# A change to a kernel

A Trainium2 kernel in Tile for eight cores. Each change is traced through the code before it is run; then its result is given, and at the end why.

## The inputs

From the reference program:

~~~python
kernel_name = 'mk_adj_ffn_d2_adj_r2_b25ad5'
~~~

The reference program's inputs, by name, type and shape, before any split over the cores:

~~~text
x: bfloat16 [4096, 128]
adj: bfloat16 [4096, 4096]
L0_gnn_spatial_x: bfloat16 [4096, 128]
L0_gnn_W_f: bfloat16 [128, 128]
L0_gnn_b_f: bfloat16 [128]
L0_gnn_W_s: bfloat16 [128, 128]
L0_gnn_b_s: bfloat16 [128]
L0_gnn_W_att: bfloat16 [256, 1]
L0_gnn_b_att: bfloat16 [1]
L0_ffn_U_i: bfloat16 [128, 128]
L0_ffn_V_i: bfloat16 [128, 128]
L0_ffn_b_i: bfloat16 [128]
L0_ffn_U_f: bfloat16 [128, 128]
L0_ffn_V_f: bfloat16 [128, 128]
L0_ffn_b_f: bfloat16 [128]
L0_ffn_U_c: bfloat16 [128, 128]
L0_ffn_V_c: bfloat16 [128, 128]
L0_ffn_b_c: bfloat16 [128]
L0_ffn_U_o: bfloat16 [128, 128]
L0_ffn_V_o: bfloat16 [128, 128]
L0_ffn_b_o: bfloat16 [128]
L1_gnn_Wqkv: bfloat16 [128, 384]
L1_gnn_bqkv: bfloat16 [384]
L1_gnn_Wout: bfloat16 [128, 128]
L1_gnn_bout: bfloat16 [128]
L1_gnn_graph_bias: bfloat16 [1, 1, 1]
L1_ffn_Wg: bfloat16 [128, 8]
L1_ffn_bg: bfloat16 [8]
L1_ffn_bias: bfloat16 [8]
L1_ffn_W1: bfloat16 [8, 128, 256]
L1_ffn_b1: bfloat16 [8, 256]
L1_ffn_W2: bfloat16 [8, 256, 128]
L1_ffn_b2: bfloat16 [8, 128]
~~~

## The kernel

This version passes the check below. Parts that the changes do not touch are left out, as marked.

~~~python
import contextlib
from concourse import mybir
import concourse.bass as bass
from concourse import masks
ALL = ("core_a", "core_b", "hbm")
F32 = mybir.dt.float32
BF16 = mybir.dt.bfloat16
AF = mybir.ActivationFunctionType
ALU = mybir.AluOpType
ET = mybir.EngineType
NCORE = 8
N = 4096
D = 128
R = N // NCORE
T = R // 128
KT = N // 128
HD = 32
NE = 8
# ... lines 19 to 24 stand in the diff
    return {
        "x": (ALL, None),
        "adj": (ALL, None),
        "L0_gnn_spatial_x": (ALL, None),
    }
def kernel(tc, ins, outs):
    nc = tc.nc
    groups = [list(range(NCORE))]
    out = outs[0][:]
    x_d, adj_d, sp_d = ins["x"][:], ins["adj"][:], ins["L0_gnn_spatial_x"][:]
    st = contextlib.ExitStack()
    with st:
        const = st.enter_context(tc.sbuf_pool(name="const", bufs=1))
        big = st.enter_context(tc.sbuf_pool(name="big", bufs=1))
        work = st.enter_context(tc.sbuf_pool(name="work", bufs=1))
        s0 = tc.sbuf_pool(name="s0", bufs=1)
        s0p = s0.__enter__()
        pid_v = nc.vector.partition_id()
        HC0 = 2048
        A = [[s0p.tile([128, HC0], BF16, name=f"A{t}_{j}") for j in range(2)] for t in range(T)]
        xz = [s0p.tile([128, T, D], BF16, name=f"xz{c}") for c in range(2)]
# ... lines 46 to 49 left out
        for j in range(2):
            nc.sync.dma_start(out=A[0][j][:], in_=adj_d[0:128, j * HC0:(j + 1) * HC0])
        for c, src in enumerate((x_d, sp_d)):
            nc.scalar.dma_start(out=xz[c][:], in_=src.rearrange("(t p) f -> p t f", p=128))
        Wfs = const.tile([128, 2, D], BF16, name="Wfs")
        for c, n in enumerate(("L0_gnn_W_f", "L0_gnn_W_s")):
            nc.scalar.dma_start(out=Wfs[:, c, :], in_=ins[n][:])
        for t in range(1, T):
            for j in range(2):
                nc.sync.dma_start(out=A[t][j][:], in_=adj_d[t * 128:(t + 1) * 128, j * HC0:(j + 1) * HC0])
        rows = const.tile([8, D], BF16, name="rows")
        nc.sync.dma_start(out=rows[0:1, :], in_=ins["L0_gnn_b_f"][:].unsqueeze(0))
        nc.sync.dma_start(out=rows[1:2, :], in_=ins["L0_gnn_b_s"][:].unsqueeze(0))
        nc.sync.dma_start(out=rows[2:5, :], in_=ins["L1_gnn_bqkv"][:].rearrange("(c f) -> c f", c=3))
        nc.sync.dma_start(out=rows[5:6, :], in_=ins["L1_gnn_bout"][:].unsqueeze(0))
        nc.sync.dma_start(out=rows[6:8, :], in_=ins["L0_gnn_W_att"][:].rearrange("(c p) o -> c (p o)", p=128))
        sc = const.tile([128, 2], BF16, name="sc")
        nc.sync.dma_start(out=sc[:, 0:1], in_=ins["L0_gnn_b_att"][:].unsqueeze(0).to_broadcast([128, 1]))
        nc.sync.dma_start(out=sc[:, 1:2], in_=ins["L1_gnn_graph_bias"][:].rearrange("a b c -> a (b c)").to_broadcast([128, 1]))
        Ug = const.tile([128, 3, D], BF16, name="Ug")
        Vg = const.tile([128, 3, D], BF16, name="Vg")
        brow = const.tile([1, 3, D], BF16, name="brow")
        for gi, g in enumerate(("i", "c", "o")):
            nc.sync.dma_start(out=Ug[:, gi, :], in_=ins[f"L0_ffn_U_{g}"][:])
            nc.sync.dma_start(out=Vg[:, gi, :], in_=ins[f"L0_ffn_V_{g}"][:])
            nc.sync.dma_start(out=brow[:, gi, :], in_=ins[f"L0_ffn_b_{g}"][:].unsqueeze(0))
        Wqkv = cload(nc.sync, "Wqkv", [128, 3 * D], ins["L1_gnn_Wqkv"][:])
        Wout = cload(nc.sync, "Wout", [128, D], ins["L1_gnn_Wout"][:])
        W1 = cload(nc.sync, "W1", [128, NE, 256], ins["L1_ffn_W1"][:].rearrange("e d h -> d e h"))
        W2 = cload(nc.sync, "W2", [128, NE, 2, D], ins["L1_ffn_W2"][:].rearrange("e (p c) d -> p e c d", c=2))
        b1r = cload(nc.sync, "b1r", [NE, 256], ins["L1_ffn_b1"][:])
        b2 = cload(nc.sync, "b2", [NE, D], ins["L1_ffn_b2"][:])
        Wg = cload(nc.sync, "Wg", [128, NE], ins["L1_ffn_Wg"][:])
        bgr = const.tile([1, 2, NE], BF16, name="bgr")
        nc.sync.dma_start(out=bgr[:, 0, :], in_=ins["L1_ffn_bg"][:].unsqueeze(0))
        nc.sync.dma_start(out=bgr[:, 1, :], in_=ins["L1_ffn_bias"][:].unsqueeze(0))
        identf = const.tile([128, 128], F32, name="identf")
        masks.make_identity(nc, identf[:])
        ident = const.tile([128, 128], BF16, name="ident")
        nc.vector.tensor_copy(ident[:], identf[:])
        onesb = const.tile([128, 128], BF16, name="onesb")
        nc.vector.memset(onesb[:], 1.0)
        epsd = const.tile([128, 2], F32, name="epsd")
        nc.vector.memset(epsd[:, 0:1], 1e-9)
        nc.vector.memset(epsd[:, 1:2], 1e-5)
        nc.scalar.preload_act_table_set(LNEXP)
        onesf = const.tile([128, 128], F32, name="onesf")
        nc.vector.memset(onesf[:], 1.0)
        avgb = const.tile([128, 128], BF16, name="avgb")
        nc.vector.memset(avgb[:], 1.0 / D)
        cenf = const.tile([128, 128], F32, name="cenf")
        nc.vector.tensor_scalar(cenf[:], identf[:], -1.0 / D, None, op0=ALU.add)
        cenb = const.tile([128, 128], BF16, name="cenb")
        nc.vector.tensor_copy(cenb[:], cenf[:])
        cenh = const.tile([128, 128], BF16, name="cenh")
        nc.vector.tensor_scalar(cenh[:], cenf[:], 0.5, None, op0=ALU.mult)
        AT = big.tile([128, KT, R], BF16, name="AT")
        E = [big.tile([128, 4, R], BF16, name=f"E{g}") for g in range(KT // 4)]
        x1T = big.tile([128, R], F32, name="x1T")
        xTb = big.tile([128, R], BF16, name="xTb")
        halo_in = big.tile([128, 8, W], BF16, name="halo_in")
        xe = big.tile([128, W + R], BF16, name="xe")
        vmask = const.tile([1, 9, W], BF16, name="vmask")
# ... lines 113 to 118 stand in the diff
            for t in range(T):
                nc.vector.bn_stats(st6[:, t, :], xz[0][:, t, :])
                nc.vector.bn_aggr(mv[:, t, :], st6[:, t, :])
            lnv = work.tile([128, T], F32, name="lnv")
            nc.scalar.activation(lnv[:], mv[:, :, 1], AF.Ln, bias=epsd[:, 1:2])
            rs0 = work.tile([128, T], F32, name="rs0")
            nc.scalar.activation(rs0[:], lnv[:], AF.Exp, scale=-0.5)
            xn0 = s0p.tile([128, T, D], BF16, name="xn0")
            for t in range(T):
                nc.vector.tensor_scalar(xn0[:, t, :], xz[0][:, t, :], mv[:, t, 0:1], rs0[:, t:t + 1],
                                        op0=ALU.subtract, op1=ALU.mult)
            zw_ps = []
            for c, src in enumerate((xn0, xz[1])):
                tp = pst.tile([128, 2 * R], BF16, name="tp")
                for t in range(T):
                    nc.tensor.transpose(tp[:, t * 128:(t + 1) * 128], src[:, t, :], ident[:])
                srcT = s0p.tile([128, R], BF16, name=f"srcT{c}")
                nc.scalar.copy(srcT[:], tp[:, 0:R])
                zp = ps.tile([128, T, D], F32, name=f"zw{c}")
# ... lines 138 to 140 left out
            tp = pst.tile([128, 2 * R], BF16, name="tp")
            for t in range(T):
                nc.tensor.transpose(tp[:, t * 128:(t + 1) * 128], xz[0][:, t, :], ident[:])
            nc.scalar.copy(xTb[:], tp[:, 0:R])
            deg_ps = ps.tile([128, T], F32, name="deg_ps")
            for t in range(T):
                for g in range(KT // 8):
                    tp = pst.tile([128, 2 * R], BF16, name="tp")
                    for i in range(8):
                        k = g * 8 + i
                        nc.tensor.transpose(tp[:, i * 128:(i + 1) * 128],
                                            A[t][k // 16][:, (k % 16) * 128:(k % 16 + 1) * 128], ident[:])
                    dst = AT[:, g * 8:(g + 1) * 8, t * 128:(t + 1) * 128]
                    src = tp.rearrange("p (k q) -> p k q", k=8)
                    if g % 2 == 0:
                        nc.vector.tensor_copy(dst, src)
                    else:
                        nc.scalar.copy(dst, src)
# ... lines 159 to 166 stand in the diff
            zall = [s0p.tile([128, NCORE, T, D], BF16, name=f"zall{c}") for c in range(2)]
            for c in range(2):
                nc.vector.tensor_tensor(z[c][:], zw_ps[c][:], dinv[:].unsqueeze(2).to_broadcast([128, T, D]), op=ALU.mult)
            with tc.collective(replica_groups=groups, shared_outs=[zall[0][:], zall[1][:]], sems=2) as cc:
                for c in range(2):
                    inc = cc.remote_dma_broadcast_einops(zall[c].rearrange("p r t f -> p r (t f)"), z[c].rearrange("p t f -> p (t f)"),
                                                         remote_sem=cc.sems[c], repeat="R p f -> S p R f")
                    cc.wait_inc(cc.sems[c], inc, acquire=[zall[c][:]])
            c_ps = ps.tile([128, 8], F32, name="deg_ps")
            rowsf = const.tile([8, D], F32, name="rowsf")
            nc.vector.tensor_copy(rowsf[:], rows[:])
            nc.tensor.transpose(c_ps[:], rowsf[:], identf[0:8, 0:8])
            nc.vector.tensor_copy(cols[:], c_ps[:])
            wattb = const.tile([128, 2, 128], BF16, name="wattb")
            for c in range(2):
                nc.vector.tensor_scalar(wattb[:, c, :], onesf[:], cols[:, 6 + c:7 + c], None, op0=ALU.mult)
            scf = const.tile([128, 2], F32, name="scf")
            nc.vector.tensor_copy(scf[:], sc[:])
            hba = const.tile([128, 1], F32, name="hba")
            nc.vector.tensor_scalar(hba[:], sc[:, 0:1], 0.5, None, op0=ALU.mult)
            Us = const.tile([128, 3, D], BF16, name="Us")
            Vs = const.tile([128, 3, D], BF16, name="Vs")
            bs = const.tile([1, 3, D], BF16, name="bs")
            for gi, su in enumerate((0.5, 1.0, 0.5)):
                nc.vector.tensor_scalar(Us[:, gi, :], Ug[:, gi, :], su, None, op0=ALU.mult)
                nc.vector.tensor_scalar(Vs[:, gi, :], Vg[:, gi, :], su * 0.5, None, op0=ALU.mult)
                nc.vector.tensor_scalar(bs[:, gi, :], brow[:, gi, :], su, None, op0=ALU.mult)
# ... lines 194 to 196 left out
            nc.vector.tensor_copy(vrow[:, 0:W], vmask.rearrange("o r w -> o (r w)")[:, bass.ds(pid_v * W, W)])
            nc.vector.memset(halo[:, 0, :], 0.0)
            b1 = const.tile([128, 2, NE], F32, name="b1")
            b1f = const.tile([NE, 256], F32, name="b1f")
            nc.vector.tensor_copy(b1f[:], b1r[:])
            b1_ps = ps.tile([128, 2, NE], F32, name="deg_ps")
            for c in range(2):
                nc.tensor.transpose(b1_ps[:, c, :], b1f[:, c::2], identf[0:8, 0:8])
            nc.vector.tensor_copy(b1[:], b1_ps[:])
            bgs = const.tile([1, NE], F32, name="bgs")
            nc.vector.tensor_add(bgs[:], bgr[:, 0, :], bgr[:, 1, :])
            Wgf = const.tile([128, NE], F32, name="Wgf")
            nc.vector.tensor_copy(Wgf[:], Wg[:])
            dg = work.tile([128, T, 128], F32, name="dg")
            nc.vector.tensor_tensor(dg[:], identf[:].unsqueeze(1).to_broadcast([128, T, 128]),
                                    dinv[:].unsqueeze(2).to_broadcast([128, T, 128]), op=ALU.mult)
            db_ps = ps.tile([128, R], F32, name="deg_ps")
            nc.tensor.matmul(db_ps[:], onesf[:], dg.rearrange("p t q -> p (t q)"), start=True, stop=True)
            dbc = work.tile([128, R], F32, name="dbc")
            nc.scalar.copy(dbc[:], db_ps[:])
            m_ps = [ps.tile([128, R], F32, name=f"m{c}") for c in range(2)]
            H = [work.tile([128, R], BF16, name=f"H{c}") for c in range(2)]
            with tc.manual_schedule(engines={ET.PE, ET.DVE, ET.Activation}):
                a_ps = ps.tile([128, R], F32, name="zw0")
                xc_ps = ps.tile([128, R], F32, name="zw1")
                nc.scalar.preload_act_table_set(EXPTANH)
                for c in range(2):
                    for k in range(KT):
                        nc.tensor.matmul(m_ps[c][:], zall[c][:, k // T, k % T, :], AT[:, k, :],
                                         start=(k == 0), stop=(k == KT - 1))
                    if c == 0:
                        nc.tensor.matmul(xc_ps[:], cenb[:], xTb[:], start=True, stop=False)
                    if c == 1:
                        nc.tensor.matmul(a_ps[:], wattb[:, 0, :], H[0][:], start=True, stop=False)
                        nc.tensor.matmul(xc_ps[:], cenh[:], H[0][:], start=False, stop=False)
                    m = work.tile([128, R], BF16, name=f"msg{c}")
                    nc.vector.tensor_mul(m[:], m_ps[c][:], dbc[:])
                    nc.vector.tensor_scalar(H[c][:], m[:], cols[:, c:c + 1], 0.0, op0=ALU.add, op1=ALU.max)
                nc.tensor.matmul(a_ps[:], wattb[:, 1, :], H[1][:], start=False, stop=True)
                nc.tensor.matmul(xc_ps[:], cenh[:], H[1][:], start=False, stop=False)
                ta = work.tile([128, R], BF16, name="ta")
                nc.scalar.activation(ta[:], a_ps[:], AF.Tanh, scale=0.5, bias=hba[:])
                nc.scalar.preload_act_table_set(LNEXP)
                df = work.tile([128, R], BF16, name="df")
                nc.vector.tensor_sub(df[:], H[0][:], H[1][:])
                sm = work.tile([128, R], F32, name="sm")
                nc.vector.tensor_add(sm[:], H[0][:], H[1][:])
                t2 = work.tile([128, R], BF16, name="t2")
                nc.vector.tensor_mul(t2[:], df[:], ta[:])
# ... lines 246 to 264 stand in the diff
        late = st.enter_context(tc.sbuf_pool(name="late", bufs=1))
# ... lines 266 to 275 stand in the diff
            nc.vector.tensor_copy(halo[:, 1:, :], halo_in[:])
            nc.vector.tensor_copy(xe[:, 0:W], halo.rearrange("p r w -> p (r w)")[:, bass.ds(pid_v * W, W)])
            xc2 = ps1.tile([128, R], F32, name="xc2")
            def preload(s):
                g_ig = ps.tile([128, 2, B], F32, name="g_ig")
                g_o = ps.tile([128, B], F32, name="g_o")
                sl = slice(s, s + (B - 1) * L + 1, L)
                tgt = (g_ig[:, 0, :], g_ig[:, 1, :], g_o[:])
                for gi in range(3):
                    nc.tensor.matmul(tgt[gi], Us[:, gi, :], xe[:, sl], start=(gi != 1), stop=False, skip_group_check=True)
                for gi in range(3):
                    nc.tensor.matmul(tgt[gi], bs[:, gi, :], vrow[:, sl], start=False, stop=(s == 0), skip_group_check=True)
                return g_ig, g_o, tgt
            nxt = preload(0)
            Hp = HC = None
            for s in range(W + L):
                g_ig, g_o, tgt = nxt
                if s > 0:
                    for gi in range(3):
                        nc.tensor.matmul(tgt[gi], Vs[:, gi, :], Hp, start=False, stop=True, skip_group_check=True)
                if s + 1 < W + L:
                    nxt = preload(s + 1)
                if s == 1:
                    nc.tensor.matmul(xc2[:], cenf[:], x1T[:], start=True, stop=False, skip_group_check=True)
                tg = rec.tile([128, 2, B], F32, name="tg")
                nc.scalar.activation(tg[:], g_ig[:], AF.Tanh)
                to = rec.tile([128, B], F32, name="to")
                nc.scalar.activation(to[:], g_o[:], AF.Tanh)
                C = ps1.tile([128, B], F32, name="C")
                if s > 0:
                    u = rec.tile([128, B], F32, name="u")
                    nc.vector.scalar_tensor_tensor(u[:], tg[:, 0, :], 1.0, tg[:, 1, :], op0=ALU.add, op1=ALU.mult)
                    nc.vector.tensor_add(C[:], u[:], HC[:])
                else:
# ... lines 310 to 321 stand in the diff
                    nc.scalar.activation(ex[:], AT[:, k, :], AF.Exp, scale=scf[:, 1:2])
                    mk = rec.tile([128, R], BF16, name="mk")
                    nc.gpsimd.tensor_scalar(mk[:], AT[:, k, :], 0.0, 0.0, op0=ALU.is_equal, op1=ALU.is_equal)
                    nc.vector.tensor_mul(E[k // 4][:, k % 4, :], ex[:], mk[:])
                if s == W + L - 2:
                    nc.scalar.preload_act_table_set(EXPTANH)
            nc.scalar.preload_act_table_set(LNEXP)
# ... lines 329 to 339 stand in the diff
        attn = big.tile([128, R], BF16, name="attn")
        Wc = const.tile([128, D], BF16, name="Wc")
        cbo = const.tile([128, 1], F32, name="cbo")
# ... lines 343 to 363 stand in the diff
                    s_ps = ps.tile([128, 2, R], F32, name="s_ps")
                    for i in range(2):
                        h = hp * 2 + i
                        nc.tensor.matmul(s_ps[:, i, :], KTt[k // T][h * HD:(h + 1) * HD, (k % T) * 128:(k % T + 1) * 128],
# ... lines 368 to 374 stand in the diff
                for hp in range(2):
                    p = pp.tile([128, 2, R], BF16, name="p")
                    nc.scalar.activation(p[:], cur[hp][:], AF.Exp)
                    pm = pp.tile([128, 2, R], BF16, name="pm")
# ... lines 379 to 385 stand in the diff
                    hs = slice(h * HD, (h + 1) * HD)
                    nc.tensor.matmul(num[hs, :], Vt[k // T][:, k % T, hs], pms[h // 2][:, h % 2, :], start=(k == 0), stop=(k == KT - 1), skip_group_check=True)
# ... lines 388 to 476 stand in the diff
        nc.sync.dma_start(out=out.rearrange("(r t p) f -> p r t f", r=NCORE, p=128), in_=o_all.rearrange("p r (t f) -> p r t f", t=T))
~~~

## The check

Each version is built for the chip and then run in the instruction-level simulator with its race detector on. The run must end, and the outputs must be finite and agree with the reference within bounds. A version can fail by a data race, a semaphore race, a deadlock, NaN or inf, wrong values, a read of memory that it has not written, or a refusal by the build. The simulator fills memory that was never written with NaN and refuses most reads of bytes that still belong to an earlier tile. Tile gives a tile its slot at its first write; tiles of one tag take their slots in the order in which the code first writes them, while other ready work may be reordered; a deadlock over slots is found when the kernel is built. The race detector takes semaphore waits and drains, with what follows from them, as order. Queue order serves between TensorE's matmuls and transposes, except in the row-tile case below; on another engine it does not order a compute instruction's write after an earlier compute instruction's read, whatever the distance. It also counts as data races, when nothing orders them, two engines on one PSUM bank and 32-partition quadrant, reads included; two matmuls from different row tiles of one tiling mode into one bank and quadrant; and two Pool instructions in which different Q7 cores both read or both write the same 16 partitions, the cores being counted from each operand's start partition. A wait on an engine's compute instruction covers its earlier compute instructions. Most reads of SBUF or PSUM bytes last written under another tensor's name are refused, padding included.

## Change 1, to the kernel above

~~~diff
--- before.py
+++ after.py
@@ -19,6 +19,11 @@
 L = 8
 B = R // L
 W = 28
+TOL = 2.0 ** -8
+MW = 520
+I32 = mybir.dt.int32
+BL = 32
+FORCE = False
 LNEXP = "natural_log_exp_and_others"
 EXPTANH = "exp_and_others"
 def input_shard_spec():
@@ -113,6 +118,19 @@
         vrow = const.tile([1, W + R], BF16, name="vrow")
         halo = big.tile([128, 9, W], BF16, name="halo")
         cols = const.tile([128, 8], F32, name="cols")
+        def layer_norm_tail(xc, v_ps, outs_, bias=0.0):
+            sq = work.tile([128, R], BF16, name="sq")
+            nc.scalar.activation(sq[:], xc, AF.Square, bias=bias)
+            nc.tensor.matmul(v_ps, avgb[:], sq[:], start=True, stop=True)
+            lv = work.tile([128, R], F32, name="lv")
+            nc.scalar.activation(lv[:], v_ps, AF.Ln, bias=epsd[:, 1:2])
+            rstd = work.tile([128, R], F32, name="rstd")
+            nc.scalar.activation(rstd[:], lv[:], AF.Exp, scale=-0.5)
+            for o in outs_:
+                if isinstance(bias, float):
+                    nc.vector.tensor_mul(o, xc, rstd[:])
+                else:
+                    nc.vector.scalar_tensor_tensor(o, xc, bias, rstd[:], op0=ALU.add, op1=ALU.mult)
         with tc.psum_pool(name="ps0t", bufs=3) as pst, tc.psum_pool(name="ps0", bufs=1) as ps:
             st6 = work.tile([128, T, 6], F32, name="st6")
             mv = work.tile([128, T, 2], F32, name="mv")
@@ -159,8 +177,10 @@
                 for k in range(KT):
                     nc.tensor.matmul(deg_ps[:, t:t + 1], AT[:, k, t * 128:(t + 1) * 128], onesb[:, 0:1],
                                      start=(k == 0), stop=(k == KT - 1))
+            degs = work.tile([128, T], F32, name="degs")
             lnd = work.tile([128, T], F32, name="lnd")
             nc.scalar.activation(lnd[:], deg_ps[:], AF.Ln, bias=epsd[:, 0:1])
+            nc.vector.tensor_copy(degs[:], deg_ps[:])
             dinv = work.tile([128, T], F32, name="dinv")
             nc.scalar.activation(dinv[:], lnd[:], AF.Exp, scale=-0.5)
             z = [s0p.tile([128, T, D], BF16, name=f"z{c}") for c in range(2)]
@@ -246,19 +266,6 @@
                 nc.tensor.matmul(xc_ps[:], cenh[:], t2[:], start=False, stop=True)
                 nc.vector.tensor_add(sm[:], sm[:], t2[:])
                 nc.vector.scalar_tensor_tensor(x1T[:], sm[:], 0.5, xTb[:], op0=ALU.mult, op1=ALU.add)
-                def layer_norm_tail(xc, v_ps, outs_, bias=0.0):
-                    sq = work.tile([128, R], BF16, name="sq")
-                    nc.scalar.activation(sq[:], xc, AF.Square, bias=bias)
-                    nc.tensor.matmul(v_ps, avgb[:], sq[:], start=True, stop=True)
-                    lv = work.tile([128, R], F32, name="lv")
-                    nc.scalar.activation(lv[:], v_ps, AF.Ln, bias=epsd[:, 1:2])
-                    rstd = work.tile([128, R], F32, name="rstd")
-                    nc.scalar.activation(rstd[:], lv[:], AF.Exp, scale=-0.5)
-                    for o in outs_:
-                        if isinstance(bias, float):
-                            nc.vector.tensor_mul(o, xc, rstd[:])
-                        else:
-                            nc.vector.scalar_tensor_tensor(o, xc, bias, rstd[:], op0=ALU.add, op1=ALU.mult)
                 layer_norm_tail(xc_ps[:], a_ps[:], [xe[:, W:]])
                 nc.scalar.preload_act_table_set(EXPTANH)
         s0.__exit__(None, None, None)
@@ -266,10 +273,19 @@
         with tc.collective(replica_groups=groups, shared_outs=[halo_in[:]], sems=1) as cc:
             inc = cc.remote_dma_broadcast_einops(halo_in[:], xe[:, R:R + W], remote_sem=cc.sems[0], repeat="R p f -> S p R f")
             cc.wait_inc(cc.sems[0], inc, acquire=[halo_in[:]])
+        x1a = late.tile([128, NCORE, R], F32, name="x1a")
+        with tc.collective(replica_groups=groups, shared_outs=[x1a[:]], sems=1) as cc:
+            inc = cc.remote_dma_broadcast_einops(x1a[:], x1T[:], remote_sem=cc.sems[0], repeat="R p f -> S p R f")
+            cc.wait_inc(cc.sems[0], inc, acquire=[x1a[:]])
         Hall = big.tile([128, B, L], BF16, name="Hall")
+        Hst = big.tile([128, B], BF16, name="Hst")
+        Cst = big.tile([128, 2, B], F32, name="Cst")
+        okc = big.tile([128, 8], F32, name="okc")
         x2T = big.tile([128, R], F32, name="x2T")
-        xn2 = big.tile([128, R], BF16, name="xn2")
-        xn2a = late.tile([128, NCORE, R], BF16, name="xn2a")
+        xn2m = big.tile([128, MW], BF16, name="xn2m")
+        xn2 = xn2m[:, 0:R]
+        xn2am = late.tile([128, NCORE, MW], BF16, name="xn2am")
+        xn2a = xn2am[:, :, 0:R]
         with tc.psum_pool(name="ps_rec", bufs=2) as ps, tc.psum_pool(name="ps_rec1", bufs=1) as ps1, \
                 tc.sbuf_pool(name="rec", bufs=3) as rec, \
                 tc.manual_schedule(engines={ET.PE, ET.DVE, ET.Activation}):
@@ -310,12 +326,14 @@
                     nc.vector.scalar_tensor_tensor(C[:], tg[:, 0, :], 1.0, tg[:, 1, :], op0=ALU.add, op1=ALU.mult)
                 tcn = ps1.tile([128, B], F32, name="tcn")
                 nc.scalar.activation(tcn[:], C[:], AF.Tanh, scale=0.5)
-                Hn = Hall[:, :, s - W] if s >= W else rec.tile([128, B], BF16, name="Hn")[:]
+                Hn = Hall[:, :, s - W] if s >= W else Hst[:] if s == W - 1 else rec.tile([128, B], BF16, name="Hn")[:]
                 nc.vector.scalar_tensor_tensor(Hn, to[:], 1.0, tcn[:], op0=ALU.add, op1=ALU.mult)
                 if s < W + L - 1:
                     HC = rec.tile([128, B], F32, name="HC")
                     nc.vector.scalar_tensor_tensor(HC[:], Hn, 0.5, C[:], op0=ALU.mult, op1=ALU.mult)
                 Hp = Hn
+                if s == W - 1 or s == W + L - 1:
+                    nc.vector.tensor_copy(Cst[:, (s - W + 1) // L, :], C[:])
                 k = s - 2
                 if 0 <= k < KT:
                     ex = rec.tile([128, R], BF16, name="ex")
@@ -329,11 +347,28 @@
             Hf = Hall.rearrange("p b l -> p (b l)")
             nc.tensor.matmul(xc2[:], cenh[:], Hf, start=False, stop=True, skip_group_check=True)
             v2 = ps1.tile([128, R], F32, name="v2")
-            layer_norm_tail(xc2[:], v2[:], [xn2[:]])
+            layer_norm_tail(xc2[:], v2[:], [xn2])
+            dd = work.tile([128, 2, B], F32, name="dd")
+            nc.vector.tensor_sub(dd[:, 0, 1:], Hst[:, 1:], Hall[:, 0:B - 1, L - 1])
+            nc.vector.tensor_sub(dd[:, 1, 1:], Cst[:, 0, 1:], Cst[:, 1, 0:B - 1])
+            nc.vector.tensor_mul(dd[:, :, 1:], dd[:, :, 1:], dd[:, :, 1:])
+            nc.vector.tensor_scalar(dd[:, :, 1:], dd[:, :, 1:], TOL * TOL, None, op0=ALU.is_le)
+            msg = xn2m[:, R:MW]
+            nc.vector.tensor_copy(msg[:, 0:1], Hst[:, 0:1])
+            nc.vector.tensor_copy(msg[:, 1:2], Hall[:, B - 1, L - 1:L])
+            ce = work.tile([128, 2], F32, name="ce")
+            nc.vector.tensor_copy(ce[:, 0:1], Cst[:, 0, 0:1])
+            nc.vector.tensor_copy(ce[:, 1:2], Cst[:, 1, B - 1:B])
+            nc.vector.tensor_copy(msg[:, 2:4], ce[:])
+            nc.vector.tensor_sub(msg[:, 4:6], ce[:], msg[:, 2:4])
+            cnt = work.tile([128, 1], F32, name="cnt")
+            nc.vector.tensor_reduce(cnt[:], dd[:, :, 1:], axis=mybir.AxisListType.XY, op=ALU.add)
+            nc.vector.tensor_copy(msg[:, 6:7], cnt[:])
+            nc.vector.memset(msg[:, 7:8], 0.0)
             nc.vector.scalar_tensor_tensor(x2T[:], Hf, 0.5, x1T[:], op0=ALU.mult, op1=ALU.add)
-        with tc.collective(replica_groups=groups, shared_outs=[xn2a[:]], sems=1) as cc:
-            inc = cc.remote_dma_broadcast_einops(xn2a[:], xn2[:], remote_sem=cc.sems[0], repeat="R p f -> S p R f")
-            cc.wait_inc(cc.sems[0], inc, acquire=[xn2a[:]])
+        with tc.collective(replica_groups=groups, shared_outs=[xn2am[:]], sems=1) as cc:
+            inc = cc.remote_dma_broadcast_einops(xn2am[:], xn2m[:], remote_sem=cc.sems[0], repeat="R p f -> S p R f")
+            cc.wait_inc(cc.sems[0], inc, acquire=[xn2am[:]])
         QT = big.tile([128, R], BF16, name="QT")
         KTt = [late.tile([128, R], BF16, name=f"KTt{r}") for r in range(NCORE)]
         Vt = [late.tile([128, T, D], BF16, name=f"Vt{r}") for r in range(NCORE)]
@@ -343,21 +378,188 @@
         x3T = big.tile([128, R], F32, name="x3T")
         xn3 = big.tile([128, R], BF16, name="xn3")
         xn3f = big.tile([128, R], F32, name="xn3f")
+        o_all = late.tile([128, NCORE, T * D], BF16, name="o_all")
+        okr = big.tile([1, 4], F32, name="okr")
+        o_own = big.tile([128, T, D], BF16, name="o_own")
+        acc = big.tile([128, T, D], F32, name="acc")
+        def post_attention(ps):
+            fin = ps.tile([128, 2, R], F32, name="s_ps")
+            xc3 = ps.tile([128, 2, R], F32, name="s_ps")
+            nc.tensor.matmul(xc3[:, 0, :], cenf[:], x2T[:], start=True, stop=False)
+            nc.tensor.matmul(fin[:, 1, 0:1], cenf[:], cols[:, 5:6], start=True, stop=True)
+            nc.vector.tensor_copy(cbo[:], fin[:, 1, 0:1])
+            nc.tensor.matmul(xc3[:, 0, :], Wc[:], attn[:], start=False, stop=True)
+            nc.tensor.matmul(fin[:, 0, :], Wout[:], attn[:], start=True, stop=True)
+            layer_norm_tail(xc3[:, 0, :], xc3[:, 1, :], [xn3[:], xn3f[:]], bias=cbo[:])
+            nc.vector.scalar_tensor_tensor(x3T[:], fin[:, 0, :], cols[:, 5:6], x2T[:], op0=ALU.add, op1=ALU.add)
+        def moe():
+            with tc.psum_pool(name="ps_g", bufs=1) as psg, tc.psum_pool(name="ps_h", bufs=4) as psh, tc.psum_pool(name="ps_y", bufs=2) as psy, \
+                    tc.sbuf_pool(name="moe", bufs=4) as mo:
+                hs_ = {}
+                def first(e):
+                    for c in range(2):
+                        h_ps = psh.tile([128, R], F32, name="h_ps")
+                        nc.tensor.matmul(h_ps[:], W1[:, e, c::2], xn3[:], start=True, stop=True)
+                        hh = mo.tile([128, R], BF16, name=f"hh{c}")
+                        nc.scalar.activation(hh[:], h_ps[:], AF.Relu, bias=b1[:, c, e:e + 1])
+                        hs_[e, c] = hh
+                first(0)
+                lg_ps = psg.tile([128, T, NE], F32, name="g_ps")
+                for t in range(T):
+                    nc.tensor.matmul(lg_ps[:, t, :], xn3f[:, t * 128:(t + 1) * 128], Wgf[:], start=True, stop=False)
+                    nc.tensor.matmul(lg_ps[:, t, :], onesf[0:1, :], bgs[:], start=False, stop=True)
+                lg = work.tile([128, T, NE], F32, name="lg")
+                nc.vector.tensor_copy(lg[:], lg_ps[:])
+                top = work.tile([128, T, 8], F32, name="top")
+                for t in range(T):
+                    nc.vector.max(top[:, t, :], lg[:, t, :])
+                dm = work.tile([128, T], F32, name="dm")
+                nc.vector.tensor_sub(dm[:], top[:, :, 1], top[:, :, 0])
+                ed = work.tile([128, T], F32, name="ed")
+                nc.scalar.activation(ed[:], dm[:], AF.Exp)
+                w1 = work.tile([128, T], F32, name="w1")
+                nc.vector.tensor_scalar(w1[:], ed[:], 1.0, None, op0=ALU.add)
+                nc.vector.reciprocal(w1[:], w1[:])
+                w2 = work.tile([128, T], F32, name="w2")
+                nc.vector.tensor_mul(w2[:], ed[:], w1[:])
+                nc.vector.tensor_sub(w1[:], w1[:], w2[:])
+                c1 = work.tile([128, T, NE], F32, name="c1")
+                c2 = work.tile([128, T, NE], F32, name="c2")
+                bcs = [128, T, NE]
+                nc.vector.tensor_tensor(c1[:], lg[:], top[:, :, 0:1].to_broadcast(bcs), op=ALU.is_ge)
+                nc.vector.tensor_tensor(c2[:], lg[:], top[:, :, 1:2].to_broadcast(bcs), op=ALU.is_ge)
+                nc.vector.tensor_mul(c1[:], c1[:], w1[:].unsqueeze(2).to_broadcast(bcs))
+                nc.vector.tensor_mul(c2[:], c2[:], w2[:].unsqueeze(2).to_broadcast(bcs))
+                cb = work.tile([128, T, NE], F32, name="cb")
+                nc.vector.tensor_add(cb[:], c1[:], c2[:])
+                ct_ps = psg.tile([NE, R], F32, name="g_ps")
+                for t in range(T):
+                    nc.tensor.transpose(ct_ps[:, t * 128:(t + 1) * 128], cb[:, t, :], identf[:])
+                combT = big.tile([NE, R], BF16, name="combT")
+                nc.vector.tensor_copy(combT[:], ct_ps[:])
+                a_ps = psg.tile([128, T, D], F32, name="g2_ps")
+                for t in range(T):
+                    nc.tensor.matmul(a_ps[:, t, :], x3T[:, t * 128:(t + 1) * 128], identf[:], start=True, stop=False)
+                    nc.tensor.matmul(a_ps[:, t, :], combT[:, t * 128:(t + 1) * 128], b2[:], start=False, stop=True)
+                nc.vector.tensor_copy(acc[:], a_ps[:])
+                for e in range(NE):
+                    if e + 1 < NE:
+                        first(e + 1)
+                    y_ps = psy.tile([128, T, D], F32, name="y_ps")
+                    for t in range(T):
+                        for c in range(2):
+                            nc.tensor.matmul(y_ps[:, t, :], hs_[e, c][:, t * 128:(t + 1) * 128], W2[:, e, c, :], start=(c == 0), stop=(c == 1))
+                    for t in range(T):
+                        dst = o_own if e == NE - 1 else acc
+                        nc.vector.scalar_tensor_tensor(dst[:, t, :], y_ps[:, t, :], cb[:, t, e:e + 1], acc[:, t, :], op0=ALU.mult, op1=ALU.add)
+        def kv(r, ps):
+            kv_ps = ps.tile([128, 2, R], F32, name="s_ps")
+            nc.tensor.matmul(kv_ps[:, 0, :], Wqkv[:, D:2 * D], xn2a[:, r, :], start=True, stop=True)
+            for t in range(T):
+                nc.tensor.matmul(kv_ps[:, 1, t * 128:(t + 1) * 128], xn2a[:, r, t * 128:(t + 1) * 128],
+                                 Wqkv[:, 2 * D:3 * D], start=True, stop=True)
+            nc.vector.tensor_scalar(KTt[r][:], kv_ps[:, 0, :], cols[:, 3:4], None, op0=ALU.add)
+            nc.vector.tensor_copy(Vt[r].rearrange("p t d -> p (t d)"), kv_ps[:, 1, :])
+        def fallback():
+            hA = o_all.rearrange("p r f -> p (r f)")
+            scr = AT.rearrange("p k q -> p (k q)")
+            S = scr[:, 0:2 * N].bitcast(F32)
+            P = scr[:, 2 * N:3 * N]
+            Ar = scr[:, 3 * N:4 * N]
+            PT = [E[g].rearrange("p a b -> p (a b)").rearrange("p (k q) -> p k q", q=128) for g in range(2)]
+            with tc.psum_pool(name="fb_ps", bufs=1) as ps, tc.sbuf_pool(name="fb", bufs=1) as fb:
+                Hc = fb.tile([128, 1], BF16, name="Hc")
+                Cc = fb.tile([128, 1], F32, name="Cc")
+                xb = fb.tile([128, BL], BF16, name="xb")
+                hb = fb.tile([128, BL], BF16, name="hb")
+                G = fb.tile([128, 3, BL], F32, name="G")
+                tg = fb.tile([128, 3], F32, name="fb_tg")
+                uu = fb.tile([128, 2], F32, name="fb_u")
+                mk = fb.tile([128, R], F32, name="fb_mk")
+                mx = fb.tile([128, 2], F32, name="fb_mx")
+                Qr = fb.tile([128, 128], BF16, name="Qr")
+                av = fb.tile([128, 128], BF16, name="av")
+                xc = ps.tile([128, R], F32, name="fb_xc")
+                v = ps.tile([128, R], F32, name="fb_v")
+                for r in range(NCORE):
+                    nc.tensor.matmul(xc[:], cenf[:], x1a[:, r, :], start=True, stop=True)
+                    layer_norm_tail(xc[:], v[:], [xn2am[:, r, 0:R]])
+                nc.vector.memset(Hc[:], 0.0)
+                nc.vector.memset(Cc[:], 0.0)
+                for r in range(NCORE):
+                    with tc.For_i(0, R, BL) as i:
+                        nc.vector.tensor_copy(xb[:], xn2am[:, r, 0:R][:, bass.ds(i, BL)])
+                        g_ps = v[:, 0:3 * BL].rearrange("p (g f) -> p g f", g=3)
+                        for gi in range(3):
+                            nc.tensor.matmul(g_ps[:, gi, :], Us[:, gi, :], xb[:], start=True, stop=False)
+                            nc.tensor.matmul(g_ps[:, gi, :], bs[:, gi, :], onesb[0:1, 0:BL], start=False, stop=True)
+                        nc.vector.tensor_copy(G[:], g_ps)
+                        for j in range(BL):
+                            for gi in range(3):
+                                nc.tensor.matmul(xc[:, gi:gi + 1], Vs[:, gi, :], Hc[:], start=True, stop=True)
+                            nc.vector.tensor_add(tg[:], xc[:, 0:3], G[:, :, j])
+                            nc.scalar.activation(tg[:], tg[:], AF.Tanh)
+                            nc.vector.scalar_tensor_tensor(uu[:, 0:1], tg[:, 0:1], 1.0, tg[:, 1:2], op0=ALU.add, op1=ALU.mult)
+                            nc.vector.scalar_tensor_tensor(uu[:, 1:2], Hc[:], 0.5, Cc[:], op0=ALU.mult, op1=ALU.mult)
+                            nc.vector.tensor_add(Cc[:], uu[:, 0:1], uu[:, 1:2])
+                            nc.scalar.activation(uu[:, 0:1], Cc[:], AF.Tanh, scale=0.5)
+                            nc.vector.scalar_tensor_tensor(Hc[:], tg[:, 2:3], 1.0, uu[:, 0:1], op0=ALU.add, op1=ALU.mult)
+                            nc.vector.tensor_copy(hb[:, j:j + 1], Hc[:])
+                        nc.vector.tensor_copy(hA[:, r * R:(r + 1) * R][:, bass.ds(i, BL)], hb[:])
+                for r in range(NCORE):
+                    nc.vector.scalar_tensor_tensor(x1a[:, r, :], hA[:, r * R:(r + 1) * R], 0.5, x1a[:, r, :], op0=ALU.mult, op1=ALU.add)
+                    nc.tensor.matmul(xc[:], cenf[:], x1a[:, r, :], start=True, stop=True)
+                    layer_norm_tail(xc[:], v[:], [xn2am[:, r, 0:R]])
+                nc.vector.tensor_copy(x2T[:], x1a[:, bass.ds(pid_v, 1), :].rearrange("p o f -> p (o f)"))
+                nc.vector.tensor_copy(xn2m[:], xn2am[:, bass.ds(pid_v, 1), :].rearrange("p o f -> p (o f)"))
+                nc.tensor.matmul(xc[:], Wqkv[:, 0:D], xn2, start=True, stop=True)
+                nc.vector.tensor_scalar(QT[:], xc[:], cols[:, 2:3], HD ** -0.5, op0=ALU.add, op1=ALU.mult)
+            with tc.psum_pool(name="fb_kv", bufs=1) as ps:
+                for r in range(NCORE):
+                    kv(r, ps)
+            with tc.psum_pool(name="fb_ps2", bufs=1) as ps, tc.sbuf_pool(name="fb2", bufs=1) as fb:
+                mk = fb.tile([128, R], F32, name="fb_mk")
+                mx = fb.tile([128, 2], F32, name="fb_mx")
+                xc = ps.tile([128, R], F32, name="fb_xc")
+                o_ps = ps.tile([128, 128], F32, name="fb_o")
+                tp = ps.tile([128, 2 * R], BF16, name="fb_tp")
+                for t in range(T):
+                    qs = slice(t * 128, (t + 1) * 128)
+                    nc.sync.dma_start(out=Ar, in_=adj_d[qs, :])
+                    for h in range(4):
+                        hs = slice(h * HD, (h + 1) * HD)
+                        for r in range(NCORE):
+                            ks = slice(r * R, (r + 1) * R)
+                            nc.tensor.matmul(xc[:], QT[hs, qs], KTt[r][hs, :], start=True, stop=True)
+                            nc.vector.scalar_tensor_tensor(S[:, ks], Ar[:, ks], scf[:, 1:2], xc[:], op0=ALU.mult, op1=ALU.add)
+                            nc.vector.tensor_scalar(mk[:], Ar[:, ks], 0.0, None, op0=ALU.not_equal)
+                            nc.vector.tensor_mul(S[:, ks], S[:, ks], mk[:])
+                            nc.vector.tensor_scalar(mk[:], mk[:], 1e9, -1e9, op0=ALU.mult, op1=ALU.add)
+                            nc.vector.tensor_add(S[:, ks], S[:, ks], mk[:])
+                        nc.vector.tensor_reduce(mx[:, 0:1], S, axis=mybir.AxisListType.X, op=ALU.max)
+                        nc.vector.tensor_scalar(S, S, mx[:, 0:1], None, op0=ALU.subtract)
+                        nc.scalar.activation(S, S, AF.Exp)
+                        nc.vector.tensor_reduce(mx[:, 1:2], S, axis=mybir.AxisListType.X, op=ALU.add)
+                        nc.vector.reciprocal(mx[:, 1:2], mx[:, 1:2])
+                        nc.vector.tensor_scalar(P, S, mx[:, 1:2], None, op0=ALU.mult)
+                        for g in range(KT // 8):
+                            for i in range(8):
+                                k = g * 8 + i
+                                nc.tensor.transpose(tp[:, i * 128:(i + 1) * 128], P[:, k * 128:(k + 1) * 128], ident[:])
+                            nc.vector.tensor_copy(PT[g // 2][:, (g % 2) * 8:(g % 2 + 1) * 8, :], tp.rearrange("p (k q) -> p k q", k=8))
+                        for k in range(KT):
+                            nc.tensor.matmul(o_ps[hs, :], Vt[k // T][:, k % T, hs], PT[k // 16][:, k % 16, :], start=(k == 0), stop=(k == KT - 1), skip_group_check=True)
+                        nc.vector.tensor_scalar(attn[hs, qs], o_ps[hs, :], cols[hs, 4:5], None, op0=ALU.add)
+            with tc.psum_pool(name="fb_ps3", bufs=2) as ps:
+                post_attention(ps)
+            moe()
         with tc.psum_pool(name="ps_acc", bufs=1) as psa, tc.psum_pool(name="ps_s", bufs=3) as ps, tc.sbuf_pool(name="pp", bufs=4) as pp, \
                 tc.manual_schedule(engines={ET.PE, ET.DVE, ET.Activation}):
             num = psa.tile([128, R], F32, name="num")
             den = psa.tile([128, R], F32, name="den")
             q_ps = ps.tile([128, 2, R], F32, name="s_ps")
-            nc.tensor.matmul(q_ps[:, 0, :], Wqkv[:, 0:D], xn2[:], start=True, stop=True)
+            nc.tensor.matmul(q_ps[:, 0, :], Wqkv[:, 0:D], xn2, start=True, stop=True)
             nc.vector.tensor_scalar(QT[:], q_ps[:, 0, :], cols[:, 2:3], HD ** -0.5, op0=ALU.add, op1=ALU.mult)
-            def kv(r):
-                kv_ps = ps.tile([128, 2, R], F32, name="s_ps")
-                nc.tensor.matmul(kv_ps[:, 0, :], Wqkv[:, D:2 * D], xn2a[:, r, :], start=True, stop=True)
-                for t in range(T):
-                    nc.tensor.matmul(kv_ps[:, 1, t * 128:(t + 1) * 128], xn2a[:, r, t * 128:(t + 1) * 128],
-                                     Wqkv[:, 2 * D:3 * D], start=True, stop=True)
-                nc.vector.tensor_scalar(KTt[r][:], kv_ps[:, 0, :], cols[:, 3:4], None, op0=ALU.add)
-                nc.vector.tensor_copy(Vt[r].rearrange("p t d -> p (t d)"), kv_ps[:, 1, :])
             def scores(k):
                 res = []
                 for hp in range(2):
@@ -368,7 +570,7 @@
                                          QT[h * HD:(h + 1) * HD, :], start=True, stop=True)
                     res.append(s_ps)
                 return res
-            kv(0)
+            kv(0, ps)
             cur = scores(0)
             for k in range(KT):
                 pms = []
@@ -379,7 +581,7 @@
                     nc.vector.tensor_tensor(pm[:], p[:], E[k // 4][:, k % 4, :].unsqueeze(1).to_broadcast([128, 2, R]), op=ALU.mult)
                     pms.append(pm)
                 if k % T == 1 and k // T + 1 < NCORE:
-                    kv(k // T + 1)
+                    kv(k // T + 1, ps)
                 if k + 1 < KT:
                     cur = scores(k + 1)
                 for h in range(4):
@@ -388,89 +590,57 @@
                 for h in range(4):
                     hs = slice(h * HD, (h + 1) * HD)
                     nc.tensor.matmul(den[hs, :], onesb[:, 0:HD], pms[h // 2][:, h % 2, :], start=(k == 0), stop=(k == KT - 1), skip_group_check=True)
+                if k == 6:
+                    bnd = xn2am[:, :, R:MW]
+                    db = work.tile([128, 2, NCORE - 1], F32, name="db")
+                    db2 = work.tile([128, NCORE - 1], F32, name="db2")
+                    nc.vector.tensor_sub(db[:, 0, :], bnd[:, 1:, 0], bnd[:, 0:NCORE - 1, 1])
+                    nc.vector.tensor_sub(db[:, 1, :], bnd[:, 1:, 2], bnd[:, 0:NCORE - 1, 3])
+                    nc.vector.tensor_sub(db2[:], bnd[:, 1:, 4], bnd[:, 0:NCORE - 1, 5])
+                    nc.vector.tensor_add(db[:, 1, :], db[:, 1, :], db2[:])
+                    nc.vector.tensor_mul(db[:], db[:], db[:])
+                    nc.vector.tensor_scalar(db[:], db[:], TOL * TOL, None, op0=ALU.is_le)
+                    nc.vector.tensor_reduce(okc[:, 0:1], db[:], axis=mybir.AxisListType.XY, op=ALU.add)
+                    nc.vector.tensor_reduce(okc[:, 1:2], bnd[:, :, 6], axis=mybir.AxisListType.X, op=ALU.add)
+                    gd = work.tile([128, T], F32, name="gd")
+                    nc.vector.tensor_scalar(gd[:], degs[:], scf[:, 1:2], None, op0=ALU.mult)
+                    nc.vector.tensor_mul(gd[:], gd[:], gd[:])
+                    nc.vector.tensor_scalar(gd[:], gd[:], 900.0, None, op0=ALU.is_le)
+                    nc.vector.tensor_reduce(okc[:, 2:3], gd[:], axis=mybir.AxisListType.X, op=ALU.add)
                 if k == 4:
                     wsum = work.tile([128, 1], F32, name="wsum")
                     nc.vector.tensor_reduce(wsum[:], Wout[:], axis=mybir.AxisListType.X, op=ALU.add)
                     nc.vector.tensor_scalar(wsum[:], wsum[:], 1.0 / D, None, op0=ALU.mult)
                     nc.vector.tensor_scalar(Wc[:], Wout[:], wsum[:], None, op0=ALU.subtract)
-            lden = work.tile([128, R], F32, name="lv")
+            lden = work.tile([128, R], F32, name="lden")
             nc.scalar.activation(lden[:], den[:], AF.Ln)
             rden = work.tile([128, R], F32, name="rstd")
             nc.scalar.activation(rden[:], lden[:], AF.Exp, scale=-1.0)
             an = work.tile([128, R], BF16, name="sq")
             nc.vector.tensor_mul(an[:], num[:], rden[:])
             nc.vector.tensor_scalar(attn[:], an[:], cols[:, 4:5], None, op0=ALU.add)
-            fin = ps.tile([128, 2, R], F32, name="s_ps")
-            xc3 = ps.tile([128, 2, R], F32, name="s_ps")
-            nc.tensor.matmul(xc3[:, 0, :], cenf[:], x2T[:], start=True, stop=False)
-            nc.tensor.matmul(fin[:, 1, 0:1], cenf[:], cols[:, 5:6], start=True, stop=True)
-            nc.vector.tensor_copy(cbo[:], fin[:, 1, 0:1])
-            nc.tensor.matmul(xc3[:, 0, :], Wc[:], attn[:], start=False, stop=True)
-            nc.tensor.matmul(fin[:, 0, :], Wout[:], attn[:], start=True, stop=True)
-            layer_norm_tail(xc3[:, 0, :], xc3[:, 1, :], [xn3[:], xn3f[:]], bias=cbo[:])
-            nc.vector.scalar_tensor_tensor(x3T[:], fin[:, 0, :], cols[:, 5:6], x2T[:], op0=ALU.add, op1=ALU.add)
-        o_all = late.tile([128, NCORE, T * D], BF16, name="o_all")
-        o_own = big.tile([128, T, D], BF16, name="o_own")
-        acc = big.tile([128, T, D], F32, name="acc")
-        with tc.psum_pool(name="ps_g", bufs=1) as psg, tc.psum_pool(name="ps_h", bufs=4) as psh, tc.psum_pool(name="ps_y", bufs=2) as psy, \
-                tc.sbuf_pool(name="moe", bufs=4) as mo:
-            hs_ = {}
-            def first(e):
-                for c in range(2):
-                    h_ps = psh.tile([128, R], F32, name="h_ps")
-                    nc.tensor.matmul(h_ps[:], W1[:, e, c::2], xn3[:], start=True, stop=True)
-                    hh = mo.tile([128, R], BF16, name=f"hh{c}")
-                    nc.scalar.activation(hh[:], h_ps[:], AF.Relu, bias=b1[:, c, e:e + 1])
-                    hs_[e, c] = hh
-            first(0)
-            lg_ps = psg.tile([128, T, NE], F32, name="g_ps")
-            for t in range(T):
-                nc.tensor.matmul(lg_ps[:, t, :], xn3f[:, t * 128:(t + 1) * 128], Wgf[:], start=True, stop=False)
-                nc.tensor.matmul(lg_ps[:, t, :], onesf[0:1, :], bgs[:], start=False, stop=True)
-            lg = work.tile([128, T, NE], F32, name="lg")
-            nc.vector.tensor_copy(lg[:], lg_ps[:])
-            top = work.tile([128, T, 8], F32, name="top")
-            for t in range(T):
-                nc.vector.max(top[:, t, :], lg[:, t, :])
-            dm = work.tile([128, T], F32, name="dm")
-            nc.vector.tensor_sub(dm[:], top[:, :, 1], top[:, :, 0])
-            ed = work.tile([128, T], F32, name="ed")
-            nc.scalar.activation(ed[:], dm[:], AF.Exp)
-            w1 = work.tile([128, T], F32, name="w1")
-            nc.vector.tensor_scalar(w1[:], ed[:], 1.0, None, op0=ALU.add)
-            nc.vector.reciprocal(w1[:], w1[:])
-            w2 = work.tile([128, T], F32, name="w2")
-            nc.vector.tensor_mul(w2[:], ed[:], w1[:])
-            nc.vector.tensor_sub(w1[:], w1[:], w2[:])
-            c1 = work.tile([128, T, NE], F32, name="c1")
-            c2 = work.tile([128, T, NE], F32, name="c2")
-            bcs = [128, T, NE]
-            nc.vector.tensor_tensor(c1[:], lg[:], top[:, :, 0:1].to_broadcast(bcs), op=ALU.is_ge)
-            nc.vector.tensor_tensor(c2[:], lg[:], top[:, :, 1:2].to_broadcast(bcs), op=ALU.is_ge)
-            nc.vector.tensor_mul(c1[:], c1[:], w1[:].unsqueeze(2).to_broadcast(bcs))
-            nc.vector.tensor_mul(c2[:], c2[:], w2[:].unsqueeze(2).to_broadcast(bcs))
-            cb = work.tile([128, T, NE], F32, name="cb")
-            nc.vector.tensor_add(cb[:], c1[:], c2[:])
-            ct_ps = psg.tile([NE, R], F32, name="g_ps")
-            for t in range(T):
-                nc.tensor.transpose(ct_ps[:, t * 128:(t + 1) * 128], cb[:, t, :], identf[:])
-            combT = big.tile([NE, R], BF16, name="combT")
-            nc.vector.tensor_copy(combT[:], ct_ps[:])
-            a_ps = psg.tile([128, T, D], F32, name="g2_ps")
-            for t in range(T):
-                nc.tensor.matmul(a_ps[:, t, :], x3T[:, t * 128:(t + 1) * 128], identf[:], start=True, stop=False)
-                nc.tensor.matmul(a_ps[:, t, :], combT[:, t * 128:(t + 1) * 128], b2[:], start=False, stop=True)
-            nc.vector.tensor_copy(acc[:], a_ps[:])
-            for e in range(NE):
-                if e + 1 < NE:
-                    first(e + 1)
-                y_ps = psy.tile([128, T, D], F32, name="y_ps")
-                for t in range(T):
-                    for c in range(2):
-                        nc.tensor.matmul(y_ps[:, t, :], hs_[e, c][:, t * 128:(t + 1) * 128], W2[:, e, c, :], start=(c == 0), stop=(c == 1))
-                for t in range(T):
-                    dst = o_own if e == NE - 1 else acc
-                    nc.vector.scalar_tensor_tensor(dst[:, t, :], y_ps[:, t, :], cb[:, t, e:e + 1], acc[:, t, :], op0=ALU.mult, op1=ALU.add)
+            post_attention(ps)
+            okd = work.tile([128, R], F32, name="okd")
+            nc.gpsimd.tensor_scalar(okd[:], lden[:], -34.5, None, op0=ALU.is_ge)
+            okh = work.tile([128, R], F32, name="okh")
+            nc.gpsimd.tensor_scalar(okh[:], lden[:], 69.0, None, op0=ALU.is_le)
+            nc.gpsimd.tensor_tensor(okd[:], okd[:], okh[:], op=ALU.mult)
+        moe()
+        with tc.psum_pool(name="ps_f", bufs=1) as ps:
+            f_ps = ps.tile([1, R], F32, name="f_ps")
+            nc.tensor.matmul(f_ps[:], onesf[:, 0:1], okd[:], start=True, stop=True)
+            nc.vector.tensor_reduce(okr[:, 3:4], f_ps[:], axis=mybir.AxisListType.X, op=ALU.add)
+            f2_ps = ps.tile([1, 4], F32, name="f2_ps")
+            nc.tensor.matmul(f2_ps[:, 0:3], onesf[:, 0:1], okc[:, 0:3], start=True, stop=True)
+            nc.vector.tensor_copy(okr[:, 0:3], f2_ps[:, 0:3])
+            okt = work.tile([1, 1], F32, name="okt")
+            nc.vector.tensor_reduce(okt[:], okr[:], axis=mybir.AxisListType.X, op=ALU.add)
+            want = 128.0 * (2 * (NCORE - 1) + NCORE * 2 * (B - 1) + T) + 128.0 * R
+            badi = work.tile([1, 1], I32, name="badi")
+            nc.vector.tensor_scalar(badi[:], okt[:], want, None, op0=ALU.is_equal if FORCE else ALU.not_equal)
+        bad = nc.values_load(badi[:], min_val=0, max_val=1)
+        with tc.If(bad > 0):
+            fallback()
         with tc.collective(replica_groups=groups, shared_outs=[o_all[:]], sems=1) as cc:
             inc = cc.remote_dma_broadcast_einops(o_all[:], o_own.rearrange("p t f -> p (t f)"), remote_sem=cc.sems[0], repeat="R p f -> S p R f")
             cc.wait_inc(cc.sems[0], inc, acquire=[o_all[:]])
~~~

### Trace

1. Hunks in order.
   - Constants `TOL`, `MW`=520, `I32`, `BL`, `FORCE`.
   - `layer_norm_tail` moves to outer scope; tags sq, lv, rstd.
   - `degs` [128,4] copies `deg_ps`.
   - `x1a` [128,8,512] F32 is filled by a new collective with one semaphore.
   - `Hst`, `Cst`, `okc` are new; `xn2` and `xn2a` become views of `xn2m` [128,520] and `xn2am`.
   - At s=27 H goes to `Hst`; at s=27 and s=35 C is copied.
   - `dd`, `ce`, `cnt` and `msg` fill columns 512..519, and the collective widens.
   - `post_attention` and `moe` become functions, `kv` moves outward and takes `ps`; `fallback` is new.
   - The k==6 block fills `okc`; "lv" for `lden` becomes "lden"; Pool forms `okd`.
   - `ps_f` forms a flag, and `tc.If(bad > 0)` guards `fallback()`.

2. `layer_norm_tail` uses `work`, `avgb` and `epsd`, all made before the new place. Its only PSUM inputs to VectorE are `xc`; `rstd` is SBUF. It closes.

3. `degs`: ScalarE reads `deg_ps` for `lnd`, VectorE reads it for `degs`, both in one bank. The skill's PSUM page counts read against read as a collision. They are two tracked accesses to one tile, which Tile serializes by bank; the next user, `c_ps` of tag deg_ps, waits for the release. No open access remains.

4. Does `x1a` arrive where a peer still uses s0 memory, such as `zall`? `shared_outs=[x1a[:]]` names the destination to the collective, whose ready signals hold senders until this core has its slot. Every [512]-row is written by its sender, and the wait acquires `x1a`. The source `x1T` is written before and never rewritten. Each collective asks for its own `sems` (2 for `zall`, 1 for each of the others), so here no increment is shared.

5. Space with late in place: const about 22 KiB; big is AT 32, E 32 and about 21 more; work about 26; late is x1a 16, KTt 8, Vt 8, o_all 8, xn2am 8.1, about 48; pp is 2 tags x 4 x 2 KiB = 16. The sum is near 197 KiB of about 208. Some lines are left out, but the printed total stays over 5 KiB below the limit.

6. Recurrence. At s=27, `Hn` is `Hst[:]`, index (28-28)//8=0 for Cst; at s=35 index 8//8=1. Chunk b at s=27 has read column 8b+27, token 8b-1; `Hall[:, b-1, 7]` is token 8(b-1)+7 = 8b-1. The compared states agree in token. C is a PSUM tile of one slot: at s=28 the new C waits for the copy, which stands earlier in VectorE's order, so the manual order contains no cycle. The copy has one PSUM input.

7. `dd`: only columns 1.. are written and only 1.. are read; column 0 is never read. `cnt` is at most 2·63=126, exact in bf16. `msg` columns: 0, 1, 2:4, 4:6, 6, 7 are all written before the broadcast of 520 columns, so no unwritten byte is sent. `scalar_tensor_tensor` for x2T remains.

8. Flag arithmetic: column 0 gives 2·7=14 per partition, column 1 gives 8·126=1008, column 2 gives 4; `want` = 128·1026 + 128·512 = 131328 + 65536 = 196864, below 2^24, so the fp32 equality is exact. `okr` has columns 0:3 and 3:4 both written. `f_ps` and `f2_ps` each take a bank and are read from partition 0. `badi` is int32 holding 0 or 1. Legal operands throughout.

9. Tag change: with the old "lv", `layer_norm_tail` in `post_attention` would need the slot that `okd`, traced later, still reads. `lden` now has its own tag, so the `lv` tile finds a free slot. `rden` under rstd and `an` under sq are last read before `post_attention`. Order holds.

10. Pool: `okd`, `okh` and the product all begin at partition 0 over 128 partitions, so each Q7 core keeps its own 16; Tile places the semaphores between them. No PSUM operand: `lden` is SBUF.

11. PSUM banks: attention 2 + 3·2 = 8; moe 2+4+2 = 8; fallback 2, then 2, then 3, then 4. All fit. `moe()` is traced twice; `combT` and work tags have one slot, and all readers of the first copies precede the second writes, so no slot cycle arises.

12. Fallback views: AT has 32·512=16384 columns; S takes 0:8192 as 4096 F32, P 8192:12288, Ar 12288:16384. E[0] and E[1] hold 16·128 each; g 0..3 maps to tiles 0,0,1,1. All writes go through the same tile names. `mk`, `mx`, `Qr`, `av` of the first pool are never written and never read.

13. Row tiles in fallback: `QT[hs, qs]` with K=32 writes bank xc for h=0, then h=1. Would two row tiles meet in one bank? Between any two such matmuls VectorE reads xc, and the next write waits for that read, which itself waited for the earlier matmul. For `o_ps[hs, :]`, each h is a different quadrant, all K=128. In the loop, g_ps groups close one after another, so a `start=True` never clears an open group. A closed door on both counts.

14. Can cores disagree on `bad`? `okd` and `gd` are local, so yes. Fallback holds no collective, works from `x1a`, and uses `o_all` as scratch. A peer's final broadcast into `o_all` needs this core's ready signal, which follows the If. No unordered write follows.

15. Would the fallback give wrong values if taken? First token: Hc and Cc are zero, tg = Vs·0 + G, C = (ti+1)·tc + 0, H = (to+1)·tanh(C/2), the same recurrence as the main path. Softmax masks zero entries to -1e9. Softmax rows sum to one, so adding `cols[hs, 4:5]` after the product is the value bias as in the main path. `pid_v` is a VectorE value used on VectorE. Either branch writes `o_own` completely. ACT functions change between Tanh and Ln/Exp; how the table loads fall inside the If is not printed.

16. Forecast: no certain fault was met. The riskiest new access is the use of `o_all` as scratch inside a branch cores may take separately, closed by `shared_outs=[o_all[:]]` of the collective after the If. What remains is the builder's treatment of a loop nested in an If, and space with unprinted lines. A pass is the expectation.

Verdict before the run: it passes the check (chance of passing: 72 in 100).

### Result

The version passed the check.

## Why change 1 passed

A near version produced NaN or inf:

~~~text
concourse.bass_interp.WorkerFailure: Worker process crashed during simulation: 2 (exit code 1), 3 (exit code 1), 5 (exit code 1)
Worker 2 raised bass_rust.NonfiniteError: xn2m_744 has 1 nan elements, 0.0015024038461538462%
(The other workers' errors are in this exception's `raised`, and on stderr.)
~~~

From that version to this one:

~~~diff
--- before.py
+++ after.py
@@ -357,8 +357,13 @@
             nc.vector.tensor_copy(msg[:, 0:1], Hst[:, 0:1])
             nc.vector.tensor_copy(msg[:, 1:2], Hall[:, B - 1, L - 1:L])
-            msgf = msg[:, 2:8].bitcast(F32)
-            nc.vector.tensor_copy(msgf[:, 0:1], Cst[:, 0, 0:1])
-            nc.vector.tensor_copy(msgf[:, 1:2], Cst[:, 1, B - 1:B])
-            nc.vector.tensor_reduce(msgf[:, 2:3], dd[:, :, 1:], axis=mybir.AxisListType.XY, op=ALU.add)
+            ce = work.tile([128, 2], F32, name="ce")
+            nc.vector.tensor_copy(ce[:, 0:1], Cst[:, 0, 0:1])
+            nc.vector.tensor_copy(ce[:, 1:2], Cst[:, 1, B - 1:B])
+            nc.vector.tensor_copy(msg[:, 2:4], ce[:])
+            nc.vector.tensor_sub(msg[:, 4:6], ce[:], msg[:, 2:4])
+            cnt = work.tile([128, 1], F32, name="cnt")
+            nc.vector.tensor_reduce(cnt[:], dd[:, :, 1:], axis=mybir.AxisListType.XY, op=ALU.add)
+            nc.vector.tensor_copy(msg[:, 6:7], cnt[:])
+            nc.vector.memset(msg[:, 7:8], 0.0)
             nc.vector.scalar_tensor_tensor(x2T[:], Hf, 0.5, x1T[:], op0=ALU.mult, op1=ALU.add)
         with tc.collective(replica_groups=groups, shared_outs=[xn2am[:]], sems=1) as cc:
@@ -588,13 +593,14 @@
                 if k == 6:
                     bnd = xn2am[:, :, R:MW]
-                    bndf = work.tile([128, NCORE, 3], F32, name="bndf")
-                    nc.vector.tensor_copy(bndf[:], bnd[:, :, 2:8].bitcast(F32))
                     db = work.tile([128, 2, NCORE - 1], F32, name="db")
+                    db2 = work.tile([128, NCORE - 1], F32, name="db2")
                     nc.vector.tensor_sub(db[:, 0, :], bnd[:, 1:, 0], bnd[:, 0:NCORE - 1, 1])
-                    nc.vector.tensor_sub(db[:, 1, :], bndf[:, 1:, 0], bndf[:, 0:NCORE - 1, 1])
+                    nc.vector.tensor_sub(db[:, 1, :], bnd[:, 1:, 2], bnd[:, 0:NCORE - 1, 3])
+                    nc.vector.tensor_sub(db2[:], bnd[:, 1:, 4], bnd[:, 0:NCORE - 1, 5])
+                    nc.vector.tensor_add(db[:, 1, :], db[:, 1, :], db2[:])
                     nc.vector.tensor_mul(db[:], db[:], db[:])
                     nc.vector.tensor_scalar(db[:], db[:], TOL * TOL, None, op0=ALU.is_le)
                     nc.vector.tensor_reduce(okc[:, 0:1], db[:], axis=mybir.AxisListType.XY, op=ALU.add)
-                    nc.vector.tensor_reduce(okc[:, 1:2], bndf[:, :, 2], axis=mybir.AxisListType.X, op=ALU.add)
+                    nc.vector.tensor_reduce(okc[:, 1:2], bnd[:, :, 6], axis=mybir.AxisListType.X, op=ALU.add)
                     gd = work.tile([128, T], F32, name="gd")
                     nc.vector.tensor_scalar(gd[:], degs[:], scf[:, 1:2], None, op0=ALU.mult)
~~~

The place most easily broken is the tail of `xn2m`, a tile declared BF16 that must also carry F32 cell states. The near version wrote them through `msg[:, 2:8].bitcast(F32)`, so each F32 fills two BF16 elements, and the low one is arbitrary mantissa bits. If its eight exponent bits are all ones and its fraction is nonzero, it reads as a BF16 NaN.

Worker 2's message names `xn2m` with 1 NaN element: 1 of 128·520 = 66560 is 0.0015024 %. Within `xn2m` the two versions differ only in columns 2 to 7 of `msg`, and the repaired one is finite, so it is a low half of a `Cst` value, 256 such halves per core; the count, at most 126, has a zero low half. The text of workers 3 and 5 is not printed.

The deciding rule: the simulator tests most operands that an instruction or a DMA reads, this broadcast's source among them, in the dtype of the view through which it is read. The broadcast reads `xn2m[:]` with no bitcast, so as BF16.

The passing version writes only real BF16 numbers into that tail. `nc.vector.tensor_copy(msg[:, 2:4], ce[:])` stores the rounded state, `tensor_sub(msg[:, 4:6], ce[:], msg[:, 2:4])` the remainder, and `cnt` is exact in BF16. The reader takes both differences and adds `db2`. The two parts keep about 16 bits, ample against `TOL` = 2^-8. Column 7 is cleared, so all 520 columns are written.

On a chip. No chip run of this version is shown, and a pass in the simulator leaves that open.

The trace in hindsight. The forecast was right. Step 7 came nearest to the real risk: it showed columns 0 to 7 of `msg` written and the count exact in BF16. It did not ask whether columns 2 to 6 stay finite as BF16, which is what the near version got wrong; step 16 placed the risk in `o_all` instead. The pass settles step 16's doubt over building the loop inside the If and over space. Whether the fallback's values are right, step 15, stays not run as far as the printed result shows. Step 15's table loads inside the If and part of step 5's total rested on lines left out or the builder's placement.

To carry over. When wider numbers are packed into a narrow float tile by `bitcast`, check that every element is finite in the dtype of each view through which it is read, which is the declared dtype where the read takes no bitcast; sending a rounded part and its remainder keeps it so.
